# A change to a kernel

A Trainium2 kernel in raw Bass. Each change is traced through the code before it is run; then its result is given, and at the end why.

## The inputs

From the reference program:

~~~python
kernel_name = 'mk_decoder_preln_d1_seqx_r8_404d3a'
~~~

The reference program's inputs, by name, type and shape:

~~~text
x: float32 [4, 256, 256]
ctx_2048: float32 [4, 256, 256]
L0_attn_w_qkv: float32 [768, 256]
L0_attn_w_o: float32 [256, 256]
L0_ffn_w1: float32 [1024, 256]
L0_ffn_b1: float32 [1024]
L0_ffn_w2: float32 [256, 1024]
L0_ffn_b2: float32 [256]
~~~

## The kernel

This version passes the check below. Parts that the changes do not touch are left out, as marked.

~~~python
from contextlib import ExitStack
import concourse.bass as bass
from concourse import mybir
ALU = mybir.AluOpType
ACT = mybir.ActivationFunctionType
AX = mybir.AxisListType
F32 = mybir.dt.float32
F32R = mybir.dt.float32r
BF16 = mybir.dt.bfloat16
P = 128
MAXROW = 96
NEG = -1.0e30
ROUND = 12582912.0
EPS_LN = 1e-5
EPS_RMS = 1e-6
EPS_Q = 1e-5
S_RING = 2
T_RING = 3
class Unit:
    def __init__(self, u, kind, b, c, heads, first):
# ... lines 21 to 27 stand in the diff
        for b in range(B):
            for c in range(2):
                units.append(Unit(len(units), kind, b, c, heads, first))
                first += heads
    NU, n1 = len(units), 2 * B
    END = 8
# ... lines 34 to 48 stand in the diff
    put(n1 - 2, 4, "k2", 1)
    put(n1 - 2, END, "ctx_t", 0)
    put(n1 - 2, END, "ctx_t", 1)
    put(n1 - 1, 0, "q2", 1)
    put(n1 - 1, END, "ctx_t", 2)
    put(n1, 1, "k2", 2)
    put(n1, END, "ctx_t", 3)
    put(n1 + 1, 0, "q2", 2)
    put(n1 + 1, 1, "k2", 3)
    put(n1 + 3, 0, "q2", 3)
# ... lines 59 to 91 stand in the diff
    H, HD = 16, D // 16
    H2 = 8
    HD2 = S // H2
    INNER = w1.shape[0]
    C = S // P
    J = INNER // P
    SCALE1 = float(HD) ** -0.5
    SCALE2 = float(HD2) ** -0.5
    HC = H // 2
    R1, R2 = HD, HD2
    assert C == 2 and D == 2 * P and 3 * R2 == MAXROW and 3 * R1 <= MAXROW
    units, start, slots = plan(B)
    NU = len(units)
    steps_in_order = start + [step for u in sorted(slots) for step in slots[u]]
    gen_of = {}
    for step in steps_in_order:
        for i in range(GEN_USES.get(step[0], 0)):
            gen_of[step + (i,)] = len(gen_of)
    l_seq = {(0, b, 0): b + 1 for b in range(B)}
    for step in steps_in_order:
        if step[0] == "proj":
            l_seq[(1, step[1], 0)] = len(l_seq) + 1
        if step[0] == "spread" and units[step[1]].kind == "cross":
            l_seq[(2, units[step[1]].b, units[step[1]].c)] = len(l_seq) + 1
    with ExitStack() as stack:
        def sb(name, shape, dt=F32):
            return stack.enter_context(nc.sbuf_tensor(name, shape, dt))
# ... lines 119 to 124 left out
        xs = sb("xs", [P, B, C, D])
# ... lines 126 to 128 left out
        mask = sb("mask", [P, C, P], F32R)
        expo = sb("expo", [P, 2, 2])
        ones = sb("ones", [P, P])
        pair_ones = sb("pair_ones", [P, 2, 32])
        wq_raw = sb("wq_raw", [P, 6, D])
        wo_raw = sb("wo_raw", [P, 2, D])
        wqkv_t = sb("wqkv_t", [P, 2, 3 * D])
        wo_t = sb("wo_t", [P, 2, D])
        w_raw = sb("w_raw", [P, INNER * D // P])
# ... lines 138 to 144 stand in the diff
        stats = sb("stats", [P, 3, B, C, 6])
        mv = sb("mv", [P, 3, B, C, 2])
        var_e = sb("var_e", [P, 3, B, C])
        rstd = sb("rstd", [P, 3, B, C])
        y1 = sb("y1", [P, C, D])
        y2 = sb("y2", [P, C, D])
        x_t = sb("x_t", [P, 2, S])
        q_hi = sb("q_hi", [P, C, S], F32R)
        q_lo = sb("q_lo", [P, C, S], F32R)
        k_hi = sb("k_hi", [P, C, S], F32R)
        k_lo = sb("k_lo", [P, C, S], F32R)
        v_pad = sb("v_pad", [P, 2, C, H, 32])
# ... lines 157 to 163 stand in the diff
        rec_rows = sb("rec_rows", [P, C, P])
        ret = sb("ret", [P, S])
        attn_t = sb("attn_t", [P, 2, C, S])
        y2_hi = sb("y2_hi", [P, C, D], F32R)
        y2_lo = sb("y2_lo", [P, C, D], F32R)
        ctx_raw = sb("ctx_raw", [P, 2, C, D])
        ctx_t = sb("ctx_t", [P, B, 2, S])
        ctx_st = sb("ctx_st", [MAXROW, H2, D])
        def cross(st, b):
            return st[:, b // 2].rearrange("p (b h) c t -> p b (h c) t", b=2)[:, b % 2]
        def cross_free(eng, b):
            eng.wait_ge(s["t_full"], units[2 * (B - 2 + b // 2) + 1].end)
        y3_q = sb("y3_q", [P, C, D], BF16)
        y3_t = sb("y3_t", [P, 2, S], BF16)
        sc = sb("sc", [P, B, 16, C])
        hid = v_pad[:].rearrange("p a c h e -> p a (c h e)")
        junk = sb("junk", [P, INNER], BF16)
        h_q = w_sign[:].rearrange("p (c i) -> p c i", c=C)
        h_m = w_raw[:, 0:INNER]
        y3 = w_raw[:, INNER:INNER + C * D].rearrange("p (c f) -> p c f", c=C)
        y3_m = w_raw[:, INNER + C * D:INNER + 2 * C * D].rearrange("p (c f) -> p c f", c=C)
        h_t = sb("h_t", [P, C, J, P], BF16)
        names = """x2b_ready x_in0 x_in1 x_in2 x_in3 wqkv_in wo_in w1_in w2_in bias_in
            const_ready const_step pads0_ready pads1_ready v_pad_ready mask_done sum_ready rec_ready
            gen_full0 gen_full1 gen_free0 gen_free1
            s_full s_free t_full exp_done pv_full
              sign_done
# ... lines 191 to 194 left out
            peak2_ready scale2_out round2_done hq_ready   out_stored
            dve_step act_step pool_step""".split()
        s = {name: sem(name) for name in names}
        for name in ("q_stacked", "k_stacked", "ctx_in", "ctx_st_in", "y2_out", "q2_in"):
            s[name] = [sem(f"{name}{b}") for b in range(B)]
        x_in = [s[f"x_in{b}"] for b in range(B)]
        row_in = [s["row_in0"], s["row_in1"]]
        gen_full = [s["gen_full0"], s["gen_full1"]]
        gen_free = [s["gen_free0"], s["gen_free1"]]
        def gen(piece, i=0):
            k = gen_of[piece + (i,)]
            return k, ps_g[:, k % 2, :]
        def wait_gen_free(eng, k):
            if k >= 2:
                eng.wait_ge(gen_free[k % 2], k // 2)
        def wait_gen_done(eng, piece, i=0):
            k = gen_of[piece + (i,)]
            eng.wait_ge(gen_free[k % 2], k // 2 + 1)
        def wait_gen_full(eng, k):
            eng.wait_ge(gen_full[k % 2], k // 2 + 1)
        def stack_tiles(un):
            tiles = []
            for i in range(un.heads):
                if un.kind == "self":
                    q = q_st[:, un.b % 2, i, un.c, :]
                    k = k_st[:, un.b % 2, i, un.c, :]
                else:
                    q = cross(q_st, un.b)[:, 4 * un.c + i, :]
                    k = cross(k_st, un.b)[:, 4 * un.c + i, :]
                tiles.append((q, k))
# ... lines 225 to 230 left out
        def _(sp):
            def load_rows(b):
                if b >= 2:
                    wait_gen_done(sp, ("ctx_t", b - 2))
                sp.dma_start(ctx_raw[:, b % 2], ctx[b].rearrange("(c p) n -> p c n", p=P)).then_inc(s["ctx_in"][b], 16)
            def load_stack(b):
                if b >= 1:
                    sp.wait_ge(s["k2_ready"], b)
                for g in range(3):
                    sp.dma_start(ctx_st[R2 * g:R2 * (g + 1)],
                                 ctx[b].rearrange("(h d) n -> d h n", d=R2)).then_inc(s["ctx_st_in"][b], 16)
            def restack(b, name):
                if b >= 2:
                    sp.wait_ge(s["t_full"], units[2 * (b - 2) + 1].end)
                sp.wait_ge(s["pads0_ready" if b == 0 else "pads1_ready"], 2)
                parts, st, done = {"q": ((q_hi, q_hi, q_lo), q_st, "q_stacked"),
                                   "k": ((k_hi, k_lo, k_hi), k_st, "k_stacked")}[name]
                wait_gen_done(sp, (name, b))
                for g, part in enumerate(parts):
                    sp.dma_start(
                        st[R1 * g:R1 * (g + 1), b % 2].bitcast(F32), part[:].bitcast(F32)
                    ).then_inc(s[done][b], 16)
            def y2_store(b):
                sp.wait_ge(s["y2_hi_ready"], b + 1)
                sp.dma_start(scratch[b, 0].rearrange("(c p) f -> p c f", p=P),
                             y2_hi[:].bitcast(F32)).then_inc(s["y2_out"][b], 16)
                sp.wait_ge(s["y2_lo_ready"], b + 1)
                sp.dma_start(scratch[b, 1].rearrange("(c p) f -> p c f", p=P),
                             y2_lo[:].bitcast(F32)).then_inc(s["y2_out"][b], 16)
            def y2_stack(b):
                sp.wait_ge(s["y2_out"][b], 32)
                cross_free(sp, b)
# ... lines 263 to 275 stand in the diff
                sp.dma_start(xs[:, b], x[b].rearrange("(c p) f -> p c f", p=P)).then_inc(x_in[b], 16)
            sp.dma_start(wo_raw[:], w_o.rearrange("(o p) f -> p o f", p=P)).then_inc(s["wo_in"], 16)
            sp.dma_start(w_raw[:].rearrange("p (o f) -> p o f", o=J),
                         w1.rearrange("(o p) f -> p o f", p=P)).then_inc(s["w1_in"], 16)
            for step in steps_in_order:
                name, b = step[0], step[1]
                if name in ("q", "k"):
                    restack(b, name)
                if name == "k" and b == 0:
                    load_stack(0)
                    load_rows(0)
                    load_rows(1)
# ... lines 288 to 298 stand in the diff
                    y2_stack(b)
                if name == "k2" and b + 1 < B:
                    load_stack(b + 1)
                if name == "ctx_t" and b + 2 < B:
                    load_rows(b + 2)
                if name == "down":
                    c = step[2]
                    wait_gen_done(sp, step)
                    sp.dma_start(out[b, c * P:(c + 1) * P, :], xs[:, b, c, :]).then_inc(s["out_stored"], 16)
            sp.wait_ge(s["out_stored"], 16 * B * C)
        @block.gpsimd
        def _(pool):
            steps = [0]
            def link(ins):
                steps[0] += 1
                ins.then_inc(s["pool_step"], 1)
                pool.wait_ge(s["pool_step"], steps[0])
# ... lines 316 to 318 left out
            pool.memset(ones[:], 1.0)
# ... lines 320 to 322 left out
            link(pool.affine_select(out=ident[:], in_=ident[:], compare_op=ALU.not_equal, fill=1.0, base=0,
# ... lines 324 to 332 left out
            def lo_context(b):
                pool.wait_ge(s["k2_hi_ready"], b + 1)
                k2 = cross(k_st, b)[R2:2 * R2]
                pool.wait_ge(s["mask_done"], 4 * 2 * B)
# ... lines 337 to 340 left out
            def causal(un, i):
                pool.wait_ge(s["exp_done"], un.first + i + 1)
# ... lines 343 to 352 left out
            def quant_scale(b, c, peak, rms, root_dim, w, g, a):
                v = sc[:, b, :, c:c + 1]
                link(pool.tensor_tensor(v[:, 3], v[:, peak], v[:, rms], ALU.mult))
                link(pool.tensor_scalar(v[:, 4], v[:, 3], 1.0 / root_dim, EPS_Q, ALU.mult, ALU.max))
                link(pool.tensor_tensor(v[:, 5], v[:, 4], expo[:, 1, 0:1], ALU.pow))
                link(pool.tensor_scalar(v[:, a], v[:, 4], w_mean[:, w:w + 1], 1.0 / 127.0, ALU.mult, ALU.mult))
                link(pool.tensor_tensor(v[:, 3], v[:, 5], v[:, rms], ALU.mult))
                return pool.tensor_scalar(v[:, g], v[:, 3], 127.0 / root_dim, None, ALU.mult)
            def norm3(b, c):
                v = sc[:, b, :, c:c + 1]
                pool.wait_ge(s["rstd_ready"], l_seq[(2, b, c)])
                link(pool.tensor_tensor(v[:, 3], mv[:, 2, b, c, 1:2], rstd[:, 2, b, c:c + 1], ALU.mult))
                link(pool.tensor_tensor(v[:, 4], v[:, 3], rstd[:, 2, b, c:c + 1], ALU.mult))
                link(pool.tensor_scalar(v[:, 0], v[:, 4], EPS_RMS, None, ALU.add))
                link(pool.tensor_tensor(v[:, 1], v[:, 0], expo[:, 0, 0:1], ALU.pow))
                if (b, c) == (0, 0):
                    wait_gen_done(pool, ("w2_t", 0), 2)
                    pool.wait_ge(s["bias_in"], 32)
                pool.wait_ge(s["peak1_ready"], C * b + c + 1)
                quant_scale(b, c, 2, 1, D ** 0.5, 0, 6, 9).then_inc(s["scale1_out"], 1)
                pool.tensor_tensor(xs[:, b, c, :], xs[:, b, c, :], b2_all[:], ALU.add).then_inc(s["x2b_ready"], 1)
            for b in range(B):
                inverse_root(0, b)
                if b < 2:
                    link(pool.memset(k_st[:, b].bitcast(F32), 0.0))
                    link(pool.memset(k_st[MAXROW:MAXROW + 1, b].bitcast(F32), 1.0))
                    pool.sem_inc(s["pads0_ready" if b == 0 else "pads1_ready"], 1)
            for u in sorted(slots):
                for step in slots[u]:
                    name, b = step[0], step[1]
                    if name == "head" and 0 <= u < NU and units[u].kind == "self" and b % 2:
                        causal(units[u], b)
                    if name == "spread" and units[b].kind == "cross":
                        inverse_root(2, units[b].b, units[b].c)
                    if name == "k2" and b >= 2:
                        lo_context(b)
                    if name == "proj":
# ... lines 390 to 396 left out
                    if name == "norm3":
                        norm3(b, step[2])
                    if name == "peak":
# ... lines 400 to 402 left out
                        link(pool.tensor_scalar(v[:, 7], v[:, 10], 1.0 / INNER, EPS_RMS, ALU.mult, ALU.add))
                        link(pool.tensor_tensor(v[:, 8], v[:, 7], expo[:, 0, 0:1], ALU.pow))
                        pool.wait_ge(s["peak2_ready"], C * b + c + 1)
                        quant_scale(b, c, 11, 8, INNER ** 0.5, 1, 12, 13).then_inc(s["scale2_out"], 1)
        @block.scalar
        def _(act):
            steps = [0]
            def link(ins):
# ... lines 411 to 420 stand in the diff
                    act.activation(t_dst(i), tile.bitcast(BF16).rearrange("p (j o) -> p j o", j=J),
                                   ACT.Copy).then_inc(gen_free[k % 2], 1)
            def turned_rows(b):
                k, tile = gen(("xt", b))
                wait_gen_full(act, k)
                act.activation(x_t[:], tile.rearrange("p (f t) -> p f t", f=2), ACT.Copy).then_inc(gen_free[k % 2], 1)
            def high(b, name, hi, stacked, ready):
                k, tile = gen((name, b))
# ... lines 429 to 432 left out
            def values_in(b):
                k, tile = gen(("v", b))
# ... lines 435 to 439 left out
                dst = v_pad[:, b % 2].rearrange("p t (g r) e -> p t g r e", r=2)
                src = tile.rearrange("p (t g r d) -> p t g r d", t=C, r=2, d=HD)
                act.activation(dst[:, :, :, 0, 0:HD], src[:, :, :, 0, :], ACT.Copy)
                act.activation(dst[:, :, :, 1, HD:2 * HD], src[:, :, :, 1, :], ACT.Copy).then_inc(gen_free[k % 2], 1)
            def exp(un, i):
                if i == 0 and un.u >= 2:
                    act.wait_ge(s["pv_full"], un.u - 1)
                t = un.first + i
                act.wait_ge(s["t_full"], t + 1)
                src = ps_t[:, t % T_RING, P:512] if un.kind == "self" else ps_t[:, t % T_RING, :]
                act.activation(prob(un, i), src, ACT.Exp,
                               scale=SCALE1 if un.kind == "self" else SCALE2).then_inc(s["exp_done"], 1)
            def sums(un):
                act.wait_ge(s["pv_full"], un.u + 1)
# ... lines 454 to 460 stand in the diff
                act.wait_ge(s["gelu_done"], C * b + c + 1)
# ... lines 462 to 477 stand in the diff
            def rest(name, b):
                if name == "wo_t":
                    k, tile = gen((name, 0))
# ... lines 481 to 489 stand in the diff
                if name == "ctx_t":
                    k, tile = gen((name, b))
                    wait_gen_full(act, k)
                    act.activation(ctx_t[:, b], tile.rearrange("p (k t) -> p k t", k=2), ACT.Copy).then_inc(gen_free[k % 2], 1)
            for i in range(3):
                k, tile = gen(("wqkv_t", 0), i)
                wait_gen_full(act, k)
                src = tile.rearrange("p (f o) -> p f o", f=2)
                dst = wqkv_t[:, :, i * D:(i + 1) * D]
                if i < 2:
                    for f in range(2):
                        last = act.activation(dst[:, f].rearrange("p (c d h) -> p c h d", c=C, d=HD),
                                              src[:, f].rearrange("p (c h d) -> p c h d", c=C, d=HD), ACT.Copy)
                else:
                    last = act.activation(dst, src, ACT.Copy)
                last.then_inc(gen_free[k % 2], 1)
            for u, step in [(None, step) for step in start[1:]] + [(u, step) for u in sorted(slots) for step in slots[u]]:
                name, b = step[0], step[1]
                if name == "head" and 0 <= u < NU and b < units[u].heads:
                    exp(units[u], b)
                elif name == "sums":
                    sums(units[b])
                elif name == "xt":
                    turned_rows(b)
                elif name == "q":
                    high(b, "q", q_hi, "q_stacked", "q_hi_ready")
                elif name == "k":
# ... lines 517 to 528 stand in the diff
        def _(dve):
            steps = [0]
            def link(ins):
                steps[0] += 1
                ins.then_inc(s["dve_step"], 1)
                dve.wait_ge(s["dve_step"], steps[0])
            def row_stats(l, b, c):
                return dve.bn_stats(stats[:, l, b, c, :], xs[:, b, c, :])
            def variance(l, b, c=None):
                for i in (range(C) if c is None else [c]):
                    last = dve.bn_aggr(mv[:, l, b, i, :], stats[:, l, b, i, :])
                link(last)
                cs = slice(0, C) if c is None else slice(c, c + 1)
                dve.tensor_scalar(var_e[:, l, b, cs], mv[:, l, b, cs, 1], EPS_LN, None, ALU.add).then_inc(s["var_ready"], 1)
            def normalise(l, b, dst, c=None):
                dve.wait_ge(s["rstd_ready"], l_seq[(l, b, c or 0)])
                for i in (range(C) if c is None else [c]):
                    last = dve.tensor_scalar(dst[:, i, :], xs[:, b, i, :], mv[:, l, b, i, 0:1],
                                             rstd[:, l, b, i:i + 1], ALU.subtract, ALU.mult)
                return last
            def norm1(b):
                if b >= 1:
                    wait_gen_done(dve, ("xt", b - 1))
                normalise(0, b, y1).then_inc(s["y1_ready"], 1)
            def low(b, name, hi, lo, stacked, ready):
                k, tile = gen((name, b))
# ... lines 555 to 558 left out
                dve.tensor_tensor(lo[:], tile.rearrange("p (c t) -> p c t", c=C), hi[:].bitcast(F32),
                                  ALU.subtract).then_inc(gen_free[k % 2], 1)
            def maximum(un, i):
                h = un.first + i
                dve.wait_ge(s["s_full"], h + 1)
                tile = ps_s[:, h % S_RING, :]
                if un.kind == "self":
                    dve.tensor_reduce(mx[:, un.u % 2, i:i + 1], tile[:, 0:P], AX.X, ALU.max)
                    last = dve.tensor_reduce(mx[:, un.u % 2, 8 + i:9 + i], tile[:, 256:512], AX.X, ALU.max)
                else:
# ... lines 569 to 581 stand in the diff
                step = P // un.heads
                dve.reciprocal(rec[:, :, 0:un.heads], tile[:, 0:256].rearrange("p (c h d) -> p c h d", c=C, d=step)[:, :, :, 0]
                               ).then_inc(gen_free[k % 2], 1)
                wait_gen_done(dve, ("den", un.u), 0)
                dve.tensor_copy(rec_rows[:].rearrange("p c (h d) -> p c h d", d=step),
                                rec[:, :, 0:un.heads].unsqueeze(3).to_broadcast([P, C, un.heads, step])
                                ).then_inc(s["rec_ready"], 1)
            def attended(un):
                k, tile = gen(("spread", un.u))
                wait_gen_full(dve, k)
                dst = attn_t[:, un.b % 2, un.c, :] if un.kind == "self" else ret[:]
                dve.tensor_tensor(dst, tile[:, 0:256], summed[:, un.u % 2, 0:256], ALU.mult).then_inc(gen_free[k % 2], 1)
                if un.kind == "cross":
                    wait_gen_done(dve, ("spread", un.u))
                    link(dve.tensor_tensor(xs[:, un.b, un.c, :], xs[:, un.b, un.c, :], ret[:], ALU.add))
                    link(row_stats(2, un.b, un.c))
                    variance(2, un.b, un.c)
            def proj(b):
                k, tile = gen(("proj", b))
                wait_gen_full(dve, k)
                dve.tensor_tensor(xs[:, b], tile.rearrange("p (c f) -> p c f", c=C), xs[:, b],
                                  ALU.add).then_inc(gen_free[k % 2], 1)
                wait_gen_done(dve, ("proj", b))
                for c in range(C):
                    last = row_stats(1, b, c)
                link(last)
                variance(1, b)
            def norm2(b):
                if b >= 1:
                    dve.wait_ge(s["y2_lo_ready"], b)
                link(normalise(1, b, y2))
# ... lines 613 to 615 left out
            def split_context(b):
                dve.wait_ge(s["ctx_st_in"][b], 48)
                cross_free(dve, b)
                k2 = cross(k_st, b)
                dve.tensor_copy(k2[0:MAXROW], ctx_st[:]).then_inc(s["k2_hi_ready"], 1)
# ... lines 621 to 623 left out
                                      ALU.subtract).then_inc(s["k2_ready"], 1)
            def norm3(b, c):
                link(normalise(2, b, y3, c))
                dve.tensor_reduce(sc[:, b, 2, c:c + 1], y3[:, c, :], AX.X, ALU.max,
                                  apply_absolute_value=True).then_inc(s["peak1_ready"], 1)
            def codes(b, c):
                dve.wait_ge(s["scale1_out"], C * b + c + 1)
                link(dve.tensor_scalar(y3_m[:, c, :], y3[:, c, :], sc[:, b, 6, c:c + 1], ROUND, ALU.mult, ALU.add))
                dve.tensor_scalar(y3_q[:, c, :], y3_m[:, c, :], -ROUND, None, ALU.add).then_inc(s["y3q_ready"], 1)
# ... lines 633 to 638 stand in the diff
                    dve.scalar_tensor_tensor(out=hid[:, c, i * 512:(i + 1) * 512], in0=tile, scalar=sc[:, b, 9, c:c + 1],
                                             in1=b1_all[:, i * 512:(i + 1) * 512], op0=ALU.mult,
                                             op1=ALU.add).then_inc(gen_free[k % 2], 1)
            def peak(b, c):
                dve.wait_ge(s["gelu_done"], C * b + c + 1)
                dve.tensor_reduce(sc[:, b, 11, c:c + 1], hid[:, c, :], AX.X, ALU.max,
                                  apply_absolute_value=True).then_inc(s["peak2_ready"], 1)
            def codes2(b, c):
                dve.wait_ge(s["round2_done"], C * b + c + 1)
                dve.tensor_scalar(h_q[:, c, :], hid[:, c, :], -ROUND, None, ALU.add).then_inc(s["hq_ready"], 1)
            def down(b, c):
                k, tile = gen(("down", b, c))
                wait_gen_full(dve, k)
                dve.wait_ge(s["x2b_ready"], C * b + c + 1)
                dve.scalar_tensor_tensor(out=xs[:, b, c, :], in0=tile[:, 0:D], scalar=sc[:, b, 13, c:c + 1],
                                         in1=xs[:, b, c, :], op0=ALU.mult, op1=ALU.add).then_inc(gen_free[k % 2], 1)
            def first_norm(b):
# ... lines 656 to 658 left out
                link(last)
                variance(0, b)
            dve.memset(q_st[:, 0].bitcast(F32), 0.0).then_inc(s["pads0_ready"], 1)
            first_norm(0)
            norm1(0)
            dve.memset(v_pad[:], 0.0).then_inc(s["v_pad_ready"], 1)
            dve.memset(q_st[:, 1].bitcast(F32), 0.0).then_inc(s["pads1_ready"], 1)
            for b in range(1, B):
                first_norm(b)
            for u, step in [(None, step) for step in start] + [(u, step) for u in sorted(slots) for step in slots[u]]:
                name, b = step[0], step[1]
# ... lines 670 to 676 stand in the diff
                    attended(units[b])
                if name == "q":
                    low(b, "q", q_hi, q_lo, "q_stacked", "q_hi_ready")
                if name == "k":
                    low(b, "k", k_hi, k_lo, "k_stacked", "k_hi_ready")
                    if b + 1 < B:
                        norm1(b + 1)
                if name == "proj":
                    proj(b)
# ... lines 686 to 689 left out
                if name == "norm3":
                    norm3(b, step[2])
                if name == "codes":
                    codes(b, step[2])
                if name == "up":
                    up(b, step[2])
                if name == "peak":
                    peak(b, step[2])
                if name == "codes2":
                    codes2(b, step[2])
                if name == "down":
                    down(b, step[2])
        @block.tensor
        def _(pe):
            def turns(piece, i, blocks, idn=ident):
                k, tile = gen(piece, i)
                wait_gen_free(pe, k)
                if idn is identb:
                    tile = tile.bitcast(BF16)
                at = 0
                for src, rows in blocks:
                    last = pe.transpose(tile[0:rows, at:at + P], src, idn[:])
                    at += P
                last.then_inc(gen_full[k % 2], 1)
            def products(piece, i, groups):
                k, tile = gen(piece, i)
                wait_gen_free(pe, k)
                for a, e, terms in groups:
                    for j, (lhs, rhs) in enumerate(terms):
                        last = pe.matmul(tile[:, a:e], lhs, rhs, start=(j == 0), stop=(j == len(terms) - 1))
                last.then_inc(gen_full[k % 2], 1)
            def turned_rows(b):
                pe.wait_ge(s["y1_ready"], b + 1)
                turns(("xt", b), 0, [(y1[:, c, f * P:(f + 1) * P], P) for f in range(2) for c in range(C)])
            def projected(name, b, i):
                wait_gen_done(pe, ("xt", b))
                products((name, b), 0, [
                    (c * S, (c + 1) * S, [(wqkv_t[:, f, i * D + c * P:i * D + (c + 1) * P], x_t[:, f, :]) for f in range(2)])
                    for c in range(C)])
            def values_in(b):
                products(("v", b), 0, [
                    (c * D, (c + 1) * D, [(x_t[:, f, c * P:(c + 1) * P], wqkv_t[:, f, 2 * D:3 * D]) for f in range(2)])
                    for c in range(C)])
            def scores(un, i):
                h = un.first + i
                q, k = stack_tiles(un)[i]
                if h >= S_RING:
                    pe.wait_ge(s["s_free"], h - S_RING + 1)
                tile = ps_s[:, h % S_RING, :]
                for m in range(2):
                    last = pe.matmul(tile[:, m * 256:(m + 1) * 256], q[:, m * P:(m + 1) * P], k[:, :],
                                     start=(m == 0), stop=(un.kind == "cross" and m == 1), skip_group_check=True)
# ... lines 742 to 745 left out
            def scores_t(un, i):
                t = un.first + i
# ... lines 748 to 755 left out
            def denominators(un):
                pe.wait_ge(s["sum_ready"], un.u + 1)
                turns(("den", un.u), 0, [(summed[:, un.u % 2, 256 + c * P:256 + (c + 1) * P], P) for c in range(C)])
            def spread(un):
                pe.wait_ge(s["rec_ready"], un.u + 1)
                turns(("spread", un.u), 0, [(rec_rows[:, c, :], P) for c in range(C)])
            def values(un, i):
                if i == 0:
                    if un.kind == "self":
                        pe.wait_ge(s["mask_done"], (un.u + 1) * 4)
                    else:
                        pe.wait_ge(s["exp_done"], un.end)
                    if un.u >= 1:
                        pe.wait_ge(s["sum_ready"], un.u)
                den, j = divmod(i, un.heads // 2)
                o = 256 * den
                for g in range(4):
                    if un.kind == "self":
                        r, n = divmod(j, 2)
                        h = 2 * g + r
                        lhs = pair_ones[:, r, :] if den else v_pad[:, un.b % 2, n, 8 * un.c + h, :]
                        rhs = prob(un, h)[:, 0:P] if n else prob(un, h)[:, P:384]
                        a = o + (P if n else 0)
                    else:
                        n = j
                        at = (4 * un.c + g) * 32
                        lhs = ones[:, 0:32] if den else ctx_t[:, un.b, n, at:at + 32]
                        rhs = prob(un, g)[:, n * 256:(n + 1) * 256]
                        a = o
                    last = pe.matmul(ps_v[32 * g:32 * g + 32, a:o + 256], lhs, rhs,
                                     start=(j == 0), stop=(j == un.heads // 2 - 1))
                if i == un.heads - 1:
                    last.then_inc(s["pv_full"], 1)
            def rest(step):
                name, b = step[0], step[1]
                if name == "wo_t":
# ... lines 792 to 807 stand in the diff
                if name == "proj":
                    if b == 0:
                        wait_gen_done(pe, ("wo_t", 0))
                    wait_gen_done(pe, ("spread", 2 * b + 1))
                    products(step, 0, [
                        (c * D, (c + 1) * D, [(attn_t[:, b % 2, e, c * P:(c + 1) * P], wo_t[:, e, :]) for e in range(2)])
# ... lines 814 to 834 stand in the diff
            def head(u, i):
                un = units[u] if 0 <= u < NU else None
                nx = units[u + 1] if u + 1 < NU else None
                if i == 0 and nx and nx.kind == "self" and nx.c == 0:
                    pe.wait_ge(s["q_stacked"][nx.b], 48)
                    pe.wait_ge(s["k_stacked"][nx.b], 48)
                if i == 0 and nx and nx.kind == "cross" and nx.c == 0:
# ... lines 842 to 848 stand in the diff
                    scores(nx, i)
            pe.wait_ge(s["const_ready"], 1)
            pe.wait_ge(s["wqkv_in"], 16)
            for i in range(3):
                turns(("wqkv_t", 0), i, [(wq_raw[:, 2 * i + o, f * P:(f + 1) * P], P) for f in range(2) for o in range(2)])
            wait_gen_done(pe, ("wqkv_t", 0), 2)
            for u, step in [(None, step) for step in start[1:]] + [(u, step) for u in sorted(slots) for step in slots[u]]:
                name, b = step[0], step[1]
                if name == "head":
                    head(u, b)
# ... lines 859 to 867 stand in the diff
                    spread(units[b])
                elif name == "xt":
                    turned_rows(b)
                elif name == "q":
                    projected("q", b, 0)
                elif name == "k":
# ... lines 874 to 880 stand in the diff
_INS = ["x", "ctx_2048", "L0_attn_w_qkv", "L0_attn_w_o", "L0_ffn_w1", "L0_ffn_b1", "L0_ffn_w2", "L0_ffn_b2"]
def kernel(**inputs):
    import numpy as np
    import concourse.bacc as bacc
    from concourse.bass_utils import run_bass_kernel_spmd
    nc = bacc.Bacc("TRN2", target_bir_lowering=False, num_devices=1)
    arrays, args = {}, []
    for name in _INS:
        a = np.ascontiguousarray(inputs[name])
        arrays[f"in_{name}"] = a
        args.append(nc.dram_tensor(f"in_{name}", a.shape, mybir.dt.from_np(a.dtype), kind="ExternalInput").ap())
# ... lines 892 to 897 left out
~~~

## The check

Each version is built for the chip and then run in the instruction-level simulator with its race detector on. The run must end, and the outputs must be finite and agree with the reference within bounds. A version can fail by a data race, a semaphore race, a deadlock, NaN or inf, wrong values, a read of memory that it has not written, or a refusal by the build. The simulator fills memory that was never written with NaN and refuses most reads of bytes that still belong to an earlier tile.

## Change 1, to the kernel above

~~~diff
--- before.py
+++ after.py
@@ -21,7 +21,7 @@
         self.u, self.kind, self.b, self.c, self.heads, self.first = u, kind, b, c, heads, first
         self.end = first + heads
 GEN_USES = {"wqkv_t": 3, "wo_t": 1, "w1_t": 2, "w2_t": 3, "ctx_t": 1, "xt": 1, "q": 1, "k": 1, "v": 1,
-            "max": 1, "den": 1, "spread": 1, "proj": 1, "codes": 1, "up": 2, "codes2": 1, "down": 1}
+            "max": 1, "den": 1, "spread": 1, "proj": 1, "turn1": 1, "up": 2, "turn2": 1, "down": 1}
 def plan(B):
     units, first = [], 0
     for kind, heads in (("self", 8), ("cross", 4)):
@@ -34,15 +34,19 @@
     at = {}
     def put(u, point, *step):
         at.setdefault((u, point), []).append(step)
-    put(-1, END, "wo_t", 0)
-    put(-1, END, "w2_t", 0)
+    for i in range(4):
+        put(0, 2 * i + 1, "sign", 0, i)
+        put(2, 2 * i + 1, "sign", 1, i)
+    put(0, END, "wo_t", 0)
+    put(1, 3, "w1_t", 0)
+    put(3, 3, "w2_t", 0)
     for b in range(B):
         if b >= 1:
-            put(2 * b - 2, 5, "xt", b)
-            put(2 * b - 2, END, "q", b)
-            put(2 * b - 2, END, "k", b)
-            put(2 * b - 1, END, "v", b)
-        put(2 * b + 3, END, "proj", b)
+            put(2 * b - 3, 6, "xt", b)
+            put(2 * b - 3, END, "q", b)
+            put(2 * b - 3, END, "k", b)
+            put(2 * b - 2, END, "v", b)
+        put(2 * b + 3, 2, "proj", b)
         put(2 * b + 4, 2, "norm2", b)
     put(n1 - 2, 0, "q2", 0)
     put(n1 - 2, 1, "k2", 0)
@@ -59,33 +63,39 @@
     for b in range(B):
         for c in range(2):
             v = n1 + 2 * b + c
-            put(v + 2, 1, "norm3", b, c)
-            put(v + 2, END, "codes", b, c)
-        up = [v + 3, v + 3] if b < B - 1 else [v + 2, v + 3]
-        for c in range(2):
-            put(up[c], 0, "up", b, c)
-            put(up[c], 2, "peak", b, c)
-            put(up[c], END, "codes2", b, c)
-            put(up[c] + 1, 1, "down", b, c)
+            put(v + 2, 0, "norm3", b, c)
+            put(v + 2, 3, "codes", b, c)
+            put(v + 2, END, "turn1", b, c)
+            put(v + 3, 0, "up", b, c)
+            put(v + 3, 3, "gelu", b, c)
+            put(v + 4, 0, "peak", b, c)
+            put(v + 4, END, "round", b, c)
+            put(v + 5, -1, "codes2", b, c)
+            put(v + 5, 1, "turn2", b, c)
+            put(v + 5, 2, "down", b, c)
     slots = {}
-    for u in range(-1, NU + 4):
+    for u in range(-1, NU + 5):
         steps = []
         for i in range(8):
             if i == 0 and 0 <= u - 2 < NU:
                 steps.append(("spread", u - 2))
+            if i == 0:
+                steps += at.get((u, -1), [])
             steps.append(("head", i))
+            if i == 0 and 0 <= u < NU:
+                steps.append(("max", u, 1))
+            if u + 1 < NU and i == units[u + 1].heads // 2:
+                steps.append(("max", u + 1, 0))
             if 0 <= u - 1 < NU and i < units[u - 1].heads:
                 steps.append(("values", u - 1, i))
+            if i == 7 and 0 <= u - 1 < NU:
+                steps.append(("sums", u - 1))
             steps += at.get((u, i), [])
-        if u + 1 < NU:
-            steps.append(("max", u + 1))
-        if 0 <= u - 1 < NU:
-            steps.append(("sums", u - 1))
         steps += at.get((u, END), [])
         if 0 <= u - 1 < NU:
             steps.append(("den", u - 1))
         slots[u] = steps
-    start = [("wqkv_t", 0), ("xt", 0), ("q", 0), ("k", 0), ("v", 0), ("w1_t", 0)]
+    start = [("wqkv_t", 0), ("xt", 0), ("q", 0), ("k", 0), ("v", 0)]
     return units, start, slots
 def decoder(nc, x, ctx, w_qkv, w_o, w1, b1, w2, b2, out, scratch):
     B, S, D = x.shape
@@ -138,7 +148,7 @@
         w_sign = sb("w_sign", [P, INNER * D // P], BF16)
         w1_t = sb("w1_t", [P, 2, INNER], BF16)
         w2_t = sb("w2_t", [P, J, D], BF16)
-        w_abs = sb("w_abs", [P, 2])
+        w_abs = sb("w_abs", [P, 4, 2])
         w_mean = sb("w_mean", [P, 2])
         b1_all = sb("b1_all", [P, INNER])
         b2_all = sb("b2_all", [P, D])
@@ -157,7 +167,7 @@
         q_st = sb("q_st", [P, 2, HC, C, S], F32R)
         k_st = sb("k_st", [P, 2, HC, C, S], F32R)
         mx = sb("mx", [P, 2, 16])
-        neg = sb("neg", [HC, 2, S], F32R)
+        neg = sb("neg", [HC // 2, 2, S], F32R)
         probs = sb("probs", [P, 2, HC * 384])
         summed = sb("summed", [P, 2, 512])
         rec = sb("rec", [P, C, 8])
@@ -263,13 +273,15 @@
                 for g, part in enumerate((0, 0, 1)):
                     sp.dma_start(cross(q_st, b)[R2 * g:R2 * (g + 1)].bitcast(F32),
                                  scratch[b, part].rearrange("(h d) f -> d h f", d=R2)).then_inc(s["q2_in"][b], 16)
-            def max_rows(un):
-                wait_gen_done(sp, ("max", un.u))
+            def max_rows(un, half):
+                wait_gen_done(sp, ("max", un.u, half))
+                n = un.heads // 2
                 if un.kind == "self":
-                    dst = q_st[MAXROW:MAXROW + 1, un.b % 2, :, un.c, :]
+                    dst = q_st[MAXROW:MAXROW + 1, un.b % 2, n * half:n * (half + 1), un.c, :]
                 else:
-                    dst = cross(q_st, un.b)[MAXROW:MAXROW + 1, 4 * un.c:4 * un.c + 4, :]
-                sp.dma_start(dst.bitcast(F32), neg[0:un.heads, un.u % 2].bitcast(F32)).then_inc(row_in[un.u % 2], 16)
+                    at = 4 * un.c + n * half
+                    dst = cross(q_st, un.b)[MAXROW:MAXROW + 1, at:at + n, :]
+                sp.dma_start(dst.bitcast(F32), neg[0:n, half].bitcast(F32)).then_inc(row_in[half], 16)
             sp.dma_start(xs[:, 0], x[0].rearrange("(c p) f -> p c f", p=P)).then_inc(x_in[0], 16)
             sp.dma_start(wq_raw[:], w_qkv.rearrange("(o p) f -> p o f", p=P)).then_inc(s["wqkv_in"], 16)
             for b in range(1, B):
@@ -288,11 +300,11 @@
                     sp.dma_start(b1_all[:], bass.AP(tensor=b1.tensor, offset=b1.offset, ap=[[0, P], [1, INNER]])).then_inc(s["bias_in"], 16)
                     sp.dma_start(b2_all[:], bass.AP(tensor=b2.tensor, offset=b2.offset, ap=[[0, P], [1, D]])).then_inc(s["bias_in"], 16)
                 if name == "w1_t":
-                    sp.wait_ge(s["sign_done"], 1)
+                    sp.wait_ge(s["sign_done"], 4)
                     sp.dma_start(w_raw[:].rearrange("p (o f) -> p o f", o=C),
                                  w2.rearrange("(o p) f -> p o f", p=P)).then_inc(s["w2_in"], 16)
                 if name == "max":
-                    max_rows(units[b])
+                    max_rows(units[b], step[2])
                 if name == "norm2":
                     y2_store(b)
                 if name == "q2":
@@ -411,10 +423,15 @@
                 steps[0] += 1
                 ins.then_inc(s["act_step"], 1)
                 act.wait_ge(s["act_step"], steps[0])
-            def weights(w, w_in, col, t_dst):
-                act.wait_ge(s[w_in], 16)
-                link(act.activation(w_sign[:], w_raw[:], ACT.Abs, accum_out=w_abs[:, col:col + 1]))
-                act.activation(w_sign[:], w_raw[:], ACT.Sign).then_inc(s["sign_done"], 1)
+            def sign(w, i):
+                if i == 0:
+                    act.wait_ge(s[("w1_in", "w2_in")[w]], 16)
+                n = INNER * D // P // 4
+                link(act.activation(w_sign[:, i * n:(i + 1) * n], w_raw[:, i * n:(i + 1) * n], ACT.Abs,
+                                    accum_out=w_abs[:, i, w:w + 1]))
+                act.activation(w_sign[:, i * n:(i + 1) * n], w_raw[:, i * n:(i + 1) * n],
+                               ACT.Sign).then_inc(s["sign_done"], 1)
+            def signs_turned(w, t_dst):
                 for i in range(2):
                     k, tile = gen((w, 0), i)
                     wait_gen_full(act, k)
@@ -454,7 +471,7 @@
                 if un.u >= 2:
                     wait_gen_done(act, ("spread", un.u - 2))
                 act.activation(summed[:, un.u % 2], ps_v[:], ACT.Copy).then_inc(s["sum_ready"], 1)
-            def up(b, c):
+            def gelu(b, c):
                 for i in range(2):
                     wait_gen_done(act, ("up", b, c), i)
                 act.activation(hid[:, c, :], hid[:, c, :], ACT.Gelu).then_inc(s["gelu_done"], 1)
@@ -462,16 +479,17 @@
                 act.activation(junk[:], hid[:, c, :], ACT.Square,
                                accum_out=sc[:, b, 10, c:c + 1]).then_inc(s["sq_done"], 1)
                 act.wait_ge(s["sq_done"], C * b + c + 1)
-            def codes2(b, c):
+            def rounded(b, c):
                 act.wait_ge(s["scale2_out"], C * b + c + 1)
                 act.activation(hid[:, c, :], hid[:, c, :], ACT.Copy, scale=sc[:, b, 12, c:c + 1],
                                bias=ROUND).then_inc(s["round2_done"], 1)
-                k, tile = gen(("codes2", b, c))
+            def turned_codes2(b, c):
+                k, tile = gen(("turn2", b, c))
                 wait_gen_full(act, k)
                 act.activation(h_t[:, c], tile.bitcast(BF16).rearrange("p (j t) -> p j t", j=J),
                                ACT.Copy).then_inc(gen_free[k % 2], 1)
-            def codes(b, c):
-                k, tile = gen(("codes", b, c))
+            def turned_codes(b, c):
+                k, tile = gen(("turn1", b, c))
                 wait_gen_full(act, k)
                 act.activation(y3_t[:, :, c * P:(c + 1) * P], tile[:, 0:P].bitcast(BF16).rearrange("p (f t) -> p f t", f=2),
                                ACT.Copy).then_inc(gen_free[k % 2], 1)
@@ -481,9 +499,9 @@
                     wait_gen_full(act, k)
                     act.activation(wo_t[:], tile.rearrange("p (e o) -> p e o", e=2), ACT.Copy).then_inc(gen_free[k % 2], 1)
                 if name == "w1_t":
-                    weights("w1_t", "w1_in", 0, lambda i: w1_t[:, i, :].rearrange("p (j o) -> p j o", j=J))
+                    signs_turned("w1_t", lambda i: w1_t[:, i, :].rearrange("p (j o) -> p j o", j=J))
                 if name == "w2_t":
-                    weights("w2_t", "w2_in", 1, lambda i: w2_t[:, :, i * P:(i + 1) * P])
+                    signs_turned("w2_t", lambda i: w2_t[:, :, i * P:(i + 1) * P])
                     k, tile = gen((name, 0), 2)
                     wait_gen_full(act, k)
                     act.activation(w_mean[:], tile[:, 0:2], ACT.Copy, scale=1.0 / (INNER * D)).then_inc(gen_free[k % 2], 1)
@@ -517,12 +535,16 @@
                     high(b, "k", k_hi, "k_stacked", "k_hi_ready")
                 elif name == "v":
                     values_in(b)
-                elif name == "codes":
-                    codes(b, step[2])
-                elif name == "up":
-                    up(b, step[2])
-                elif name == "codes2":
-                    codes2(b, step[2])
+                elif name == "sign":
+                    sign(b, step[2])
+                elif name == "turn1":
+                    turned_codes(b, step[2])
+                elif name == "gelu":
+                    gelu(b, step[2])
+                elif name == "round":
+                    rounded(b, step[2])
+                elif name == "turn2":
+                    turned_codes2(b, step[2])
                 else:
                     rest(name, b)
         @block.vector
@@ -569,13 +591,13 @@
                     last = dve.tensor_reduce(mx[:, un.u % 2, 0:8].rearrange("p (m h) -> p m h", m=2)[:, :, i],
                                              tile.rearrange("p (m n) -> p m n", m=2), AX.X, ALU.max)
                 last.then_inc(s["s_free"], 1)
-            def negated(un):
-                k, tile = gen(("max", un.u))
+            def negated(un, half):
+                k, tile = gen(("max", un.u, half))
                 wait_gen_full(dve, k)
-                if un.u >= 2:
-                    dve.wait_ge(row_in[un.u % 2], 16 * (un.u // 2))
-                dve.tensor_scalar(neg[0:un.heads, un.u % 2], tile[0:un.heads, 0:256], -1.0, None,
-                                  ALU.mult).then_inc(gen_free[k % 2], 1)
+                if un.u >= 1:
+                    dve.wait_ge(row_in[half], 16 * un.u)
+                n = un.heads // 2
+                dve.tensor_scalar(neg[0:n, half], tile[0:n, 0:256], -1.0, None, ALU.mult).then_inc(gen_free[k % 2], 1)
             def denominators(un):
                 k, tile = gen(("den", un.u), 0)
                 wait_gen_full(dve, k)
@@ -633,6 +655,8 @@
             def up(b, c):
                 if (b, c) == (0, 0):
                     dve.wait_ge(s["bias_in"], 32)
+                if b >= 1:
+                    dve.wait_ge(s["hq_ready"], C * b + c - 1)
                 for i in range(2):
                     k, tile = gen(("up", b, c), i)
                     wait_gen_full(dve, k)
@@ -670,7 +694,7 @@
                 if name == "head" and u + 1 < NU and b < units[u + 1].heads:
                     maximum(units[u + 1], b)
                 if name == "max":
-                    negated(units[b])
+                    negated(units[b], step[2])
                 if name == "den":
                     denominators(units[b])
                 if name == "spread":
@@ -792,16 +816,16 @@
                     pe.wait_ge(s["wo_in"], 16)
                     turns(step, 0, [(wo_raw[:, o, e * P:(e + 1) * P], P) for e in range(2) for o in range(2)])
                 if name == "w1_t":
-                    pe.wait_ge(s["sign_done"], 1)
+                    pe.wait_ge(s["sign_done"], 4)
                     w = w_sign[:].rearrange("p (j f) -> p j f", j=J)
                     for f in range(2):
                         turns(step, f, [(w[:, j, f * P:(f + 1) * P], P) for j in range(J)], identb)
                 if name == "w2_t":
-                    pe.wait_ge(s["sign_done"], 2)
+                    pe.wait_ge(s["sign_done"], 8)
                     w = w_sign[:].rearrange("p (c j q) -> p c j q", c=C, j=J)
                     for c in range(C):
                         turns(step, c, [(w[:, c, j, :], P) for j in range(J)], identb)
-                    products(step, 2, [(0, 2, [(ones[:], w_abs[:])])])
+                    products(step, 2, [(0, 2, [(ones[:], w_abs[:, i]) for i in range(4)])])
                 if name == "ctx_t":
                     pe.wait_ge(s["ctx_in"][b], 16)
                     turns(step, 0, [(ctx_raw[:, b % 2, c, n * P:(n + 1) * P], P) for n in range(2) for c in range(C)])
@@ -814,21 +838,21 @@
                         for c in range(C)])
             def feed_forward(step):
                 name, b, c = step
-                if name == "codes":
+                if name == "turn1":
                     pe.wait_ge(s["y3q_ready"], C * b + c + 1)
                     turns(step, 0, [(y3_q[:, c, f * P:(f + 1) * P], P) for f in range(2)], identb)
                 if name == "up":
-                    wait_gen_done(pe, ("codes", b, c))
+                    wait_gen_done(pe, ("turn1", b, c))
                     if (b, c) == (0, 0):
                         wait_gen_done(pe, ("w1_t", 0), 1)
                     for i in range(2):
                         products(step, i, [
                             (0, 512, [(y3_t[:, f, c * P:(c + 1) * P], w1_t[:, f, i * 512:(i + 1) * 512]) for f in range(2)])])
-                if name == "codes2":
+                if name == "turn2":
                     pe.wait_ge(s["hq_ready"], C * b + c + 1)
                     turns(step, 0, [(h_q[:, c, j * P:(j + 1) * P], P) for j in range(J)], identb)
                 if name == "down":
-                    wait_gen_done(pe, ("codes2", b, c))
+                    wait_gen_done(pe, ("turn2", b, c))
                     if (b, c) == (0, 0):
                         wait_gen_done(pe, ("w2_t", 0), 1)
                     products(step, 0, [(0, D, [(h_t[:, c, j, :], w2_t[:, j, :]) for j in range(J)])])
@@ -842,7 +866,9 @@
                     pe.wait_ge(s["q2_in"][nx.b], 48)
                     pe.wait_ge(s["k2_ready"], nx.b + 1)
                 if i == 0 and un:
-                    pe.wait_ge(row_in[u % 2], 16 * (u // 2 + 1))
+                    pe.wait_ge(row_in[0], 16 * (u + 1))
+                if un and i == un.heads // 2:
+                    pe.wait_ge(row_in[1], 16 * (u + 1))
                 if un and i < un.heads:
                     scores_t(un, i)
                 if nx and i < nx.heads:
@@ -859,9 +885,9 @@
                 elif name == "values":
                     values(units[b], step[2])
                 elif name == "max":
-                    pe.wait_ge(s["s_free"], units[b].end)
-                    h = units[b].heads
-                    turns(step, 0, [(mx[:, b % 2, m * h:(m + 1) * h], h) for m in range(2)])
+                    h, n = units[b].heads, units[b].heads // 2
+                    pe.wait_ge(s["s_free"], units[b].first + n * (step[2] + 1))
+                    turns(step, 0, [(mx[:, b % 2, m * h + n * step[2]:m * h + n * (step[2] + 1)], n) for m in range(2)])
                 elif name == "den":
                     denominators(units[b])
                 elif name == "spread":
@@ -874,7 +900,7 @@
                     projected("k", b, 1)
                 elif name == "v":
                     values_in(b)
-                elif len(step) == 3:
+                elif name in ("turn1", "up", "turn2", "down"):
                     feed_forward(step)
                 else:
                     rest(step)
~~~

### Trace

**Step 1. Hunks in order.**
- GEN_USES: "codes"/"codes2" become "turn1"/"turn2" (ps_g banks k % 2).
- plan: "sign" steps added; w1_t, w2_t, wo_t moved; xt/q/k/v one slot earlier; proj moved to point 2; "max" split in two; sums at i = 7; point -1 added; slots up to NU+4.
- w_abs becomes [P, 4, 2]; neg becomes [4, 2, S].
- SP: max_rows per half on row_in[half]; w2 load waits for sign_done 4.
- ACT: sign in quarters; gelu, round and turn2 separated; dispatch renamed.
- DVE: negated per half; an hq_ready wait in up.
- PE: sign_done 4 and 8; four-term w_abs product; row_in waits per half; max waits on part of s_free; dispatch by name.

**Step 2. Ring keys.** With x_in0..3, B = 4, n1 = 8, NU = 16. `gen_of[step + (i,)]` gives ("max", u, half, 0), and PE, DVE and SP all ask for ("max", u, half). "codes", "codes2", "sign", "gelu" and "round" get 0 uses. On PE these fall to rest(step), which has no printed branch for them. The ring keys agree.

**Step 3. Are the max halves available in time?** Slot -1: unit 0 has 8 heads, so ("max",0,0) follows head 4. PE waits s_free >= 0+4, met by maximum 0..3. Slot 0: head(0,0) waits row_in[0] >= 16, from max_rows(0,0). Then ("max",0,1) waits s_free >= 8, all from slot -1. head(0,4) waits row_in[1] >= 16, from a DMA whose transpose PE issued after head 0. Middle: slot 7 has nx = unit 8 with 4 heads, so max(8,0) follows head 2 and waits for first+2. Last: max(15,0) in slot 14, max(15,1) in slot 15. No wait points forward.

**Step 4. Does the transpose read the right mx columns?** Self: h = 8, n = 4, half 1 gives 4:8 and 12:16; maximum writes i and 8+i. Cross: h = 4, n = 2, half 1 gives 2:4 and 6:8, against m*4+i. DVE may write later heads meanwhile, in other columns. Unit u+2 reuses the parity only after negated(u,1) waited gen_full.

**Step 5. neg and row 96.** negated(u, half) writes neg[0:n, half] after row_in[half] >= 16*u; each half gets one DMA per unit, so 16*u means unit u-1's copy has landed. n is at most 4, the tensor's partition count. Can the DMA into q_st row 96 meet scores reading it? max_rows waits on the turned maxima, which needed s_free of exactly those heads. Heads still being scored occupy other columns. scores_t heads 0..n-1 stand behind row_in[0], the rest behind `if un and i == un.heads // 2`. One semaphore never has two of these DMAs in flight, because the next negated waits first.

**Step 6. Earlier q/k/v.** b = 1: xt in slot -1 point 6, q and k at END. y1 comes from norm1(1), run on DVE in step k 0 in start. restack(1) waits pads1_ready 2, set before the slots. b = 2: slot 1 END, restack waits t_full >= units[1].end, and slot 1 contains those scores_t. b = 3: slot 3 END against unit 3, the same. Does xt(b) overwrite x_t before v(b-1) reads it? v(b-1) is in slot 2b-4, xt(b) in 2b-3; PE issues v first, and matmuls complete in program order per the Trainium skill's TensorE page; ACT writes x_t only after xt's gen_full. v(b) at 2b-2 END needs v_pad of units up to 2b-3, whose values end in slot 2b-2. ACT's guard for it lies in left-out lines; any wait up to pv_full 2b-2 can be met there.

**Step 7. Signs.** sign(0,0..3) in slot 0 read w_raw quarters of 512. SP's w2 load waits sign_done >= 4, so all four Sign reads are complete, and Abs is linked before each. PE transposes w_sign at (1,3), and ACT waits gen_full for both i before reaching sign(1,0) in slot 2. sign(1,0) waits w2_in 16. PE waits 8 at (3,3). Each of w_abs[:, 0..3] is [P,2] with both columns written: column 0 in slot 0, column 1 in slot 2. The group has start on i = 0 and stop on i = 3, one bank. w_mean is the sum of all quarters.

**Step 8. Projections.** proj(b) at (2b+3, 2) follows spread(2b+1) at the head of that slot, and PE has wait_gen_done for it. wo_t at (0,END) precedes proj(0) in slot 3. l_seq is built from the same order that pool follows. norm2(b) follows in slot 2b+4.

**Step 9. FFN stages, v = 8.** Slot 10: norm3, codes, turn1. Slot 11: up, gelu. Slot 12: peak, round. Slot 13: codes2 at -1, turn2 at 1, down at 2. Last v = 15: down in slot 20, and range(-1, 21) includes it. Slot 13 also has up(1,0) at point 0, writing hid[:,0]: codes2(0,0) precedes it on DVE, and hq_ready >= 2+0-1 = 1 is exactly its increment. up(1,1): >= 2, from codes2(0,1) in slot 14 at -1. up(3,1): 6, codes2(2,1). ACT's Square and round on that row precede round2_done.

**Step 10. Other reuse.** h_q[:,c] is rewritten two slots after turn2 read it, with DVE's down gen_full between. h_t[:,c] is written after the next turn2, which PE issues after the previous down. y3_q: up's gen_full lies between. y3_t: turn1(b,c) follows up(b-1,c) on PE. hid aliases v_pad; the last self values run in slot 8, up in slot 11. y3 in w_raw begins in slot 10, far behind sign_done 8, which PE's later results carry to DVE.

**Step 11. Cycles among ACT, pool and DVE.** At point 0 of slot U the order is peak(U-4), up(U-3), norm3(U-2). Pool's peak needs sq_done from gelu in slot U-1 and DVE's peak; round at END needs scale2_out; codes2 in the next slot needs round2_done. Every wait looks backward. Pool's first norm3 needs ("w2_t",0),2 from slot 3. sums at i = 7 follows values 7, and its spread u-2 is done.

**Step 12. Space.** Printed SBUF tensors, taking INNER = 1024, sum to 211384 bytes after the change; ident and identb would make about 212152, against about 208 KiB. The change adds 24 bytes (w_abs 8 to 32); neg keeps 2048 per partition. The margin is small and lines 126 to 128 are left out, but a 24-byte rise is unlikely to cross it.

**Step 13. Weighing.** No fault was found. The riskiest new access is the half-unit DMA into q_st row 96 beside running scores, closed by `pe.wait_ge(s["s_free"], units[b].first + n * (step[2] + 1))` and the two row_in waits. Remaining doubt lies in left-out guards and the tight space. The forecast is a pass.

Verdict before the run: it passes the check (chance of passing: 84 in 100).

### Result

The version passed the check.

## Why change 1 passed

A near version failed with a data race:

~~~text
RaceCondition: Single-core race (core 0)
WRITE(v_pad) without proper synchronization with prior op READ(v_pad) which is DVE instruction #330, but this WRITE is only synchronized with DVE instructions through #328.
Prior Instruction I-1783 : DVE TensorScalarPtr wait:S[round2_done]>=1 out=[dt.bfloat16@w_sign_set:[[2048, 128], [1, 1024]]] in=[dt.float32@v_pad_set:[[2048, 128], [1, 1024]], -12582912] op0=AluOpType.add reverse0=False op1=AluOpType.bypass reverse1=False apply_transpose=False is_tensor_scalar_addr=False is_scalar_tensor_tensor=False is_tensor_tensor_scan=False negate_second_output=False  update:S[hq_ready]++1
[cut]
~~~

From that version to this one:

~~~diff
--- before.py
+++ after.py
@@ -656,4 +656,6 @@
                 if (b, c) == (0, 0):
                     dve.wait_ge(s["bias_in"], 32)
+                if b >= 1:
+                    dve.wait_ge(s["hq_ready"], C * b + c - 1)
                 for i in range(2):
                     k, tile = gen(("up", b, c), i)
~~~

The place most likely to break is the reuse of `hid`, an alias of `v_pad`. The new plan puts `codes2` at `put(v + 5, -1, ...)` and `up` at `put(v + 3, 0, ...)`. In slot 13, DVE therefore reads `hid[:, 0]` in codes2(0,0), and up(1,0) overwrites it a few instructions later.

In the earlier passing kernel, PE turned the codes after waiting on `hq_ready`, in the END group of an earlier slot. The later `gen_full` for up then carried that order to DVE. Now `turn2` stands at point 1, behind up at point 0, so the first `gen_full` for up says nothing of that read.

The added `dve.wait_ge(s["hq_ready"], C * b + c - 1)` restores the order. It waits for 1 at up(1,0) and 6 at up(3,1), exactly the increments of codes2(0,0) and codes2(2,1).

The near version differs only by these lines. Its message names a WRITE of v_pad against the READ in DVE instruction #330, I-1783, which waits `round2_done` >= 1 and increments `hq_ready`; the write was synchronised only through #328. That the write is up(1,0) is likely, as the message does not print it.

The deciding rule comes from the message: program order on DVE alone does not order this write after the read. The Trainium skill's VectorE page reports stale same-engine read-after-write but does not measure this write-after-read; the chip outcome is not run.

The trace in hindsight. The forecast was right. Step 9 decided it: it put codes2(0,0) and up(1,0) in slot 13, and tied the waits 1, 2 and 6 to their increments. The printed tensors do sum to 211384 bytes, and 212152 follows with 768 more.

Step 13 ranked the row 96 DMA as the riskiest access, while the near version shows the `hid` reuse was the one that breaks. Step 6 rested on a left-out ACT guard for `v_pad`, and step 12 guessed at left-out tensors. The pass settles both for the build and the simulator.

To carry over. When a schedule change moves the step that carried the order of a buffer's last read behind the next writer of that buffer, check whether the writer's wait chain still passed through that read. If it did not, look for a direct wait on the last reader's semaphore, even on the same engine, and recount its value for the first and last trip.
